# A change to a kernel

A Trainium2 kernel in raw Bass. Each change is traced through the code before it is run; then its result is given, and at the end why.

## The inputs

From the reference program:

~~~python
kernel_name = 'mk_cond_resid_d2_seqx_r4_2a4fdc'
~~~

The reference program's inputs, by name, type and shape:

~~~text
x: float32 [2, 1024, 256]
itok_B_0_2: int32 [2]
itok_B_0_15: int32 [2]
L0_cond_expert_wi: float32 [4, 256, 1024]
L0_cond_expert_wo: float32 [4, 1024, 256]
L0_cond_share_wi: float32 [3, 256, 1024]
L0_cond_share_wo: float32 [3, 1024, 256]
L0_cond_gate_vecs: float32 [3, 4]
L0_cond_gate_w1: float32 [1024, 256]
L0_cond_gate_w2: float32 [256, 4]
L1_cond_fc1_w: float32 [1024, 256]
L1_cond_fc1_b: float32 [1024]
L1_cond_fc2_w: float32 [192, 1024]
L1_cond_fc2_b: float32 [192]
L1_cond_experts_w: float32 [16, 64, 1024]
L1_cond_experts_b: float32 [16, 64]
~~~

## The kernel

This version passes the check below. Parts that the changes do not touch are left out, as marked.

~~~python
import concourse.bass as bass
from concourse import mybir
from contextlib import ExitStack
def residual_moe_program(nc, x, itok_gate, itok_part, expert_wi, expert_wo, share_wi, share_wo, gate_vecs,
                         gate_w1, gate_w2, fc1_w, fc1_b, fc2_w, fc2_b, experts_w, experts_b, out):
    f32 = mybir.dt.float32
    f32r = mybir.dt.float32r
    i32 = mybir.dt.int32
    ALU = mybir.AluOpType
    ACT = mybir.ActivationFunctionType
    AX = mybir.AxisListType
    P = 128
    B, S, D = x.shape
    F = share_wi.shape[2]
    SHARED = fc2_w.shape[0]
    NSH = share_wi.shape[0]
# ... lines 17 to 19 left out
    TB = S // T
    DK = D // P
    NF = F // P
    J = NF // 2
    SHARPNESS = 10.0
    REST = SHARED - P
    Q = 32
    NQ = P // Q
    DJ, SJ = D // Q, SHARED // Q
    PASSES = [(0, 0, "share", 0), (0, 1, "share", 0), (1, 0, "share", 1), (1, 1, "share", 1),
              (2, 0, "first", None), (3, 0, "second", None), (4, 0, "share", 2), (4, 1, "share", 2),
              (5, 1, "first", None), (6, 1, "second", None), (7, 0, "last", None), (7, 1, "last", None)]
    NP = len(PASSES)
    NS = J * NP
    FIRST_PASS = [0, 2, 4, 5, 6, 8, 9, 10]
    NSETS = len(FIRST_PASS)
    L1_SET = NSETS - 1
    L1_PASS = FIRST_PASS[L1_SET]
    L1_STEP = J * L1_PASS
    ROWS_PASS = L1_PASS + 1
    W_A11, W_A22, W_A12, W_S1, W_S2, W_S3, W_S4 = range(7)
    X_B11, X_B21, X_B22, X_T1, X_T2, X_T3, X_T4 = range(7)
    PRODUCTS = {"P1": (W_A11, X_B11, 0, True, False), "P2": (W_A12, X_B21, 0, False, True),
                "P6": (W_S2, X_T2, 1, True, True), "P7": (W_S3, X_T3, 1, True, False),
                "P4": (W_A22, X_T4, 1, False, True), "P5": (W_S1, X_T1, 2, True, False),
                "P3": (W_S4, X_B22, 2, False, True)}
    ORDER = ["P1", "P6", "P2", "P7", "P5", "P4", "P3"]
    BLOCK = {"11": (1, 0), "12": (1, 1), "21": (0, 0), "22": (0, 1)}
    USED = ["11", "21", "22", "12"]
    SUMS = ["U2", "U3", "22", "21", "12"]
# ... lines 50 to 56 stand in the diff
    X_STEP = [1, J, L1_STEP, L1_STEP + J]
    HOME = {"11": 0, "22": 0, "21": 1, "12": 2}
    def made_of(s):
        return ["11", "22", "21", "12"] if s else USED
    def up_count(s, name):
        return 4 + len(ORDER) * (s - 1) + ORDER.index(name) + 1 if s else 1 + USED.index(name)
    def sum_count(s, name):
        return len(SUMS) * (s - 1) + SUMS.index(name) + 1
# ... lines 65 to 75 left out
    with ctx:
# ... lines 77 to 98 left out
        gw1 = sb("gw1", [P, (1 + NSH) * DK, D])
# ... lines 100 to 103 left out
        gate_part = sb("gate_part", [P, B, D])
        gate_hid = sb("gate_hid", [P, DK, P])
        gate_token = sb("gate_token", [P, DK])
# ... lines 107 to 142 left out
        def x_of(q, op):
            b11, b21, _, b22 = x_home(q)
            t1, t2, t3, t4 = T_HOME[q]
            return {X_B11: b11, X_B21: b21, X_B22: b22, X_T1: t1, X_T2: t2, X_T3: t3, X_T4: t4}[op]
# ... lines 147 to 197 left out
        out_taken = [sem(f"out_taken{t}") for t in range(TB)]
        pair_step = sem("pair_step")
        pair_exp_done = sem("pair_exp_done")
        token_done = sem("token_done")
        gate_sums = [sem(f"gate_sums{b}") for b in range(B)]
# ... lines 203 to 205 left out
        gate_step = sem("gate_step")
# ... lines 207 to 214 left out
        GATE_STEPS = 5
        GATE_TERMS = (1 + NSH) * DK
        GATE_PASSES = [[0, 2, 5, 6], [1, 3, 7, 9]]
        UP_SPLIT = {J * (FIRST_PASS[m] - 1) + 1 + j: (m, j) for m in range(1, NSETS) for j in range(J)}
        DN_SPLIT = {J * (FIRST_PASS[m] - 1) + 2 + j: (m, j) for m in range(1, NSETS) for j in range(J)}
        UP_SPLIT.update({0: (0, 2), 1: (0, 3), 2: (0, 0)})
        UP_SPLIT[L1_STEP + 1] = UP_SPLIT.pop(L1_STEP)
# ... lines 222 to 228 left out
        def evacuated(t, p):
            return p + 1
        @block.sync
        def _(sp):
# ... lines 233 to 260 left out
            sp.dma_start(gw1[:, :, :], gate_w1.rearrange("(n p) d -> p n d", p=P)).then_inc(gw_loaded, 16)
# ... lines 262 to 266 left out
            col = lambda v: v.rearrange("(p a) -> p a", a=1)
            with nc.allow_non_contiguous_dma(reason="biases, one element a partition"):
                sp.dma_start(b1[:, :], fc1_b.rearrange("(f p) -> p f", p=P)).then_inc(bias_loaded, 16)
                for b in range(B):
# ... lines 271 to 274 left out
                    sp.dma_start(b2[:, b, 0:1], col(fc2_b[0:P])).then_inc(bias_loaded, 16)
                    sp.dma_start(b2[0:REST, b, 1:2], col(fc2_b[P:SHARED])).then_inc(bias_loaded, 16)
# ... lines 277 to 282 left out
            def source(m):
                p = FIRST_PASS[m]
                _, b, kind, i = PASSES[p]
                if kind == "share":
                    return share_wi[i], share_wo[i]
                return expert(["first", "second"].index(kind), b)
            def load_raw(j):
# ... lines 290 to 293 left out
                up = back[:, 0, :].rearrange("p (k n c) -> p k n c", k=DK, c=Q)
# ... lines 295 to 297 left out
                for q in range(NQ):
                    part = slice(q * Q, (q + 1) * Q)
                    if j == J:
                        src = experts_w[bass.ds(e_idx[1], 1), :, :]\
                            .rearrange("a (d i) (f q c) -> i (a d) f q c", i=Q, q=NQ, c=Q)
                        for d in range(DJ - SJ):
                            sp.dma_start(rows[part, :, d, :], src[:, d, :, q, :]).then_inc(raw_in[1], 16)
                        continue
                    for k in range(DK):
                        sp.dma_start(up[part, k, :, :], fc1_w[wide, k * P + q * Q:k * P + (q + 1) * Q]
                                     .rearrange("(n i) c -> i n c", i=Q)).then_inc(raw_in[0], 16)
                    for f in range(2):
                        cols = slice((2 * j + f) * P + q * Q, (2 * j + f) * P + (q + 1) * Q)
                        sp.dma_start(dn[part, f, 0:SJ, :], fc2_w[:, cols].rearrange("(d i) c -> i d c", i=Q))\
                            .then_inc(raw_in[1], 16)
                        sp.dma_start(dn[part, f, SJ:DJ, :], experts_w[bass.ds(e_idx[0], 1), :, cols]
# ... lines 314 to 330 left out
            def load_rows():
                sp.wait_ge(wd_ready, dn_count(L1_SET, 0))
# ... lines 333 to 341 left out
            def load_back(b, o):
# ... lines 343 to 349 left out
                elif b == 0 and o == 2:
                    sp.wait_ge(held_out[0], 16 * 6)
                    sp.wait_ge(held_out[1], 16 * 6)
                    sp.wait_ge(gate_sums[1], 6)
                elif b == 0:
                    sp.wait_ge(mix_step, 1 if o == 1 else 2)
                elif o == 0:
                    sp.wait_ge(mix_step, 3)
                elif o == 1:
                    sp.wait_ge(wu_ready, set_count(L1_SET, 1))
                elif o == 2:
# ... lines 361 to 365 left out
            def hold(p, t):
                _, b, _, i = PASSES[p]
                sp.wait_ge(out_taken[t], evacuated(t, p))
# ... lines 369 to 378 left out
            for it in range(NS):
                p, j = divmod(it, J)
                if j == 0 and p and PASSES[p - 1][2] == "share":
# ... lines 382 to 388 left out
                if it - 1 in UP_SPLIT and UP_SPLIT[it - 1][0] < L1_SET:
                    m, n = UP_SPLIT[it - 1]
                    sp.wait_ge(wu_ready, set_count(m, n))
                    if m + 1 < L1_SET:
# ... lines 393 to 395 left out
                if it - 1 in DN_SPLIT and DN_SPLIT[it - 1][0] < L1_SET:
                    m, n = DN_SPLIT[it - 1]
                    sp.wait_ge(wd_ready, dn_count(m, n))
                    if m + 1 < L1_SET:
# ... lines 400 to 425 left out
                if j == J - 1 and PASSES[p][2] == "share":
# ... lines 427 to 434 left out
        def _(pool):
            def weight_sums(m, j):
                a21, a11, a22, a12, s1, s2, s3, s4 = (stage_up[:, j, i, :] for i in range(8))
                before = 4 * (set_count(m, j) - 1)
                pool.wait_ge(up_loaded[j], 32 * (m + 1))
                pool.tensor_tensor(s1, a21, a22, ALU.add).then_inc(w_sums, 1)
                pool.tensor_tensor(s3, a11, a21, ALU.subtract).then_inc(w_sums, 1)
                pool.wait_ge(w_sums, before + 1)
                pool.tensor_tensor(s2, s1, a11, ALU.subtract).then_inc(w_sums, 1)
                pool.wait_ge(w_sums, before + 3)
                pool.tensor_tensor(s4, a12, s2, ALU.subtract).then_inc(w_sums, 1)
# ... lines 446 to 459 left out
            def x_sum(q, op):
                b11, b21, b12, b22 = x_home(q)
                t1, t2, t3, t4 = T_HOME[q]
                if q == 1:
                    pool.wait_ge(x_back, 4)
                elif op == X_T1:
                    pool.wait_ge(mix_step, max(mixed(q, 0), mixed(q, 2)))
                    if q == 2:
                        pool.wait_ge(x_out[0], 16 * 4)
                elif op == X_T4:
                    pool.wait_ge(mix_step, mixed(q, 1))
                else:
                    pool.wait_ge(mix_step, max(mixed(q, 2), mixed(q, 3)))
                    if q == 2:
                        pool.wait_ge(mix_step, 4)
                if op in (X_T2, X_T4):
                    pool.wait_ge(t_made[q], 1 if op == X_T2 else 2)
                dst, a, b = {X_T1: (t1, b12, b11), X_T2: (t2, b22, t1), X_T3: (t3, b22, b12), X_T4: (t4, b21, t2)}[op]
                pool.tensor_tensor(dst, a, b, ALU.subtract).then_inc(t_made[q], 1)
            def x_low(q, op):
                pool.wait_ge(xhi_done[q], X_MADE[q].index(op) + 1)
                pool.tensor_tensor(x_lo[:, X_BATCH[q], op, :], x_of(q, op), x_hi[:, X_BATCH[q], op, :].bitcast(f32),
                                   ALU.subtract).then_inc(x_ready_pool[q], 1)
            def x_as_whole():
                pool.wait_ge(x_ready_pool[1], len(LOW_POOL[1]))
                pool.wait_ge(x_ready[1], len(LOW_DVE[1]))
                for n, op in enumerate([X_B11, X_B21, X_B22]):
                    pool.tensor_tensor(back[:, n, :], x_hi[:, 0, op, :].bitcast(f32), x_lo[:, 0, op, :].bitcast(f32),
                                       ALU.add).then_inc(x_kept, 1)
            def mixture(b, o):
# ... lines 490 to 495 stand in the diff
            pool.wait_ge(ident_made, 2)
            pool.affine_select(out=ident[:, :], in_=ident[:, :], compare_op=ALU.not_equal, fill=1.0, base=0,
                               pattern=[[-1, P]], channel_multiplier=1).then_inc(ident_made, 1)
            weight_sums(0, 1)
            up_low(0, 1)
            down_low(0, 0)
            for j in (2, 3, 0):
                weight_sums(0, j)
            for it in range(NS):
                if it in UP_SPLIT:
                    if UP_SPLIT[it][0]:
                        weight_sums(*UP_SPLIT[it])
                    up_low(*UP_SPLIT[it])
                if it in DN_SPLIT:
                    down_low(*DN_SPLIT[it])
                if it in ROWS_SPLIT:
                    rows_low(ROWS_SPLIT[it])
                if it == 1:
                    for op in (X_T1, X_T2, X_T3, X_T4):
                        x_sum(1, op)
                if it == 2:
                    for op in LOW_POOL[1]:
                        x_low(1, op)
                if it == 6:
                    x_as_whole()
                if it in MIX:
                    mixture(0, MIX[it])
                if it == 30:
                    x_low(2, X_B11)
                if it == 32:
                    x_low(2, X_B21)
                if it == 34:
                    x_sum(2, X_T1)
                    x_low(2, X_T1)
                if it == 36:
                    x_sum(2, X_T2)
                    x_low(2, X_B22)
                if it == 37:
                    x_sum(2, X_T3)
# ... lines 535 to 549 stand in the diff
                    x_sum(3, X_T4)
                    x_low(3, X_B21)
                    x_low(3, X_T4)
        @block.tensor
        def _(pe):
            def product(ps, hi_w, lo_w, hi_m, lo_m, start, stop):
                pe.matmul(ps, hi_w, hi_m, start=start, stop=False, skip_group_check=True)
                pe.matmul(ps, hi_w, lo_m, start=False, stop=False, skip_group_check=True)
                return pe.matmul(ps, lo_w, hi_m, start=False, stop=stop, skip_group_check=True)
            def wait_x(q, op):
                if op in LOW_DVE[q]:
                    pe.wait_ge(x_ready[q], LOW_DVE[q].index(op) + 1)
                elif op in LOW_POOL[q]:
                    pe.wait_ge(x_ready_pool[q], LOW_POOL[q].index(op) + 1)
            def first(blk):
                c, t = BLOCK[blk]
                ps = [up_ps[0], up_ps[1], up_ps[2], aux_ps][USED.index(blk)]
                for k in range(DK):
                    w = 2 * k + c
                    b, op = [[(0, X_B11), (0, X_B21)], [(1, 0), (0, X_B22)]][t][k]
# ... lines 570 to 578 left out
            def up(s, name):
                if s >= NS:
                    return
                p, j = divmod(s, J)
                m, b, _, _ = PASSES[p]
                w, op, n, start, stop = PRODUCTS[name]
                if name == "P1":
                    if p == FIRST_PASS[m] or p == 1 and j == 0:
                        pe.wait_ge(wu_ready, set_count(m, j))
                    pe.wait_ge(hid_ready, made_count(s - 1, "22" if s > 1 else "11"))
                if name == "P6":
                    pe.wait_ge(hid_ready, made_count(s - 1, "21"))
                if name == "P5":
                    pe.wait_ge(hid_ready, made_count(s - 1, "12" if s > 1 else "22"))
                if name == "P2":
                    pe.wait_ge(p1_saved, s)
                if name == "P7":
                    pe.wait_ge(sum_done, sum_count(s, "U2"))
                if name == "P4":
                    pe.wait_ge(sum_done, sum_count(s, "U3"))
                if name == "P3":
                    pe.wait_ge(sum_done, sum_count(s, "22"))
                if s in X_STEP:
                    wait_x(X_STEP.index(s), op)
                product(up_ps[n][:, :], wu_hi[:, j, w, :], wu_lo[:, j, w, :], x_hi[:, b, op, :], x_lo[:, b, op, :],
                        start, stop).then_inc(up_done, 1)
            def down(s, blk, k):
                if s < 0:
                    return
                p, j = divmod(s, J)
                m = PASSES[p][0]
                c, t = BLOCK[blk]
                f = 2 * j + c
                if k == 0:
                    if blk == "11":
                        if p == FIRST_PASS[m]:
                            pe.wait_ge(wd_ready, dn_count(m, j))
                        if p == ROWS_PASS:
                            pe.wait_ge(rows_ready, j + 1)
                    pe.wait_ge(hid_ready, made_count(s, blk))
                    if j == 0 and p and blk in ("11", "22"):
                        pe.wait_ge(out_taken[t], evacuated(t, p - 1))
                if s == 0:
                    pe.wait_ge(t_made[0], 4 if (blk, k) == ("11", 1) else 3)
                cols = slice(k * P, (k + 1) * P)
                n = ring(s, blk)
                start = j == 0 and blk in ("11", "22")
                stop = j == J - 1 and blk in ("21", "12")
                mm = product(out_ps[t][k][:, :], wd_hi[:, f, cols], wd_lo[:, f, cols], hid_hi[:, n, :],
                             hid_lo[:, n, :], start, stop)
                if k == DK - 1:
                    mm.then_inc(down_done, 1)
            def last_operands(it):
                down(it, "11", 0)
                down(it, "11", 1)
                up(it + 1, "P1")
                down(it, "21", 0)
                down(it, "21", 1)
                up(it + 1, "P6")
                down(it, "22", 0)
                up(it + 1, "P2")
                down(it, "22", 1)
                up(it + 1, "P7")
                up(it + 1, "P5")
                down(it, "12", 0)
                up(it + 1, "P4")
                down(it, "12", 1)
                up(it + 1, "P3")
            def turn_x(t, k):
                for j in range(T // P):
                    if k == 0 and j % 2 == 0:
                        pe.wait_ge(x_loaded[2 * t + j // 2], 16)
                    mm = pe.transpose(out_ps[t][k][:, j * P:(j + 1) * P], nat_x[:, t, j, k * P:(k + 1) * P],
                                      ident[:, :])
                mm.then_inc(x_turned, 1)
            def turn_y(b, n):
                t, k = divmod(n, DK)
                pe.wait_ge(out_taken[t], evacuated(t, L1_PASS + b))
                if b or n:
# ... lines 658 to 664 left out
            def gate_first(b):
                pe.wait_ge(gate_sums[b], GATE_TERMS)
                if b:
                    pe.wait_ge(gate_exp_done, b)
                for half in range(DK):
                    mm = pe.matmul(aux_ps[:, half * P:(half + 1) * P], gate_part[:, b, half * P:(half + 1) * P],
                                   ones[:, :], start=True, stop=True)
                mm.then_inc(gate_up, 1)
# ... lines 673 to 695 left out
            for it in range(NS):
# ... lines 697 to 699 left out
                up(it + 1, "P1")
                if it == 40:
                    gate_second(1)
                down(it, "11", 0)
                up(it + 1, "P6")
                down(it, "11", 1)
                up(it + 1, "P2")
                down(it, "21", 0)
                up(it + 1, "P7")
                if it == 28:
                    gate_first(0)
                down(it, "21", 1)
                if it == 45:
                    turn_y(0, 0)
                if it == 46:
                    turn_y(0, 2)
                up(it + 1, "P5")
                down(it, "22", 0)
                up(it + 1, "P4")
                if it == 28:
                    gate_second(0)
                down(it, "22", 1)
                up(it + 1, "P3")
                if it == 39:
                    gate_first(1)
                if it == 45:
                    turn_y(0, 1)
                if it == 46:
                    turn_y(0, 3)
                down(it, "12", 0)
                if it == NS - 1:
                    turn_y(1, 0)
                down(it, "12", 1)
            for n in range(1, 4):
                turn_y(1, n)
        @block.scalar
        def _(act):
            def load_first():
                for k in range(DK):
                    act.dma_start(stage_up[:, 0, 2 * k:2 * k + 2, :],
                                  share_wi[0][k * P:(k + 1) * P, 0:2 * P].rearrange("p (f c) -> p f c", c=P))\
# ... lines 741 to 743 left out
            def save_p1(s):
                act.wait_ge(up_done, up_count(s, "P1"))
                if s > 1:
                    act.wait_ge(sum_done, sum_count(s - 1, "U2"))
                act.copy(p1_copy[:, :], up_ps[0][:, :]).then_inc(p1_saved, 1)
            def high(s, blk):
                c, _ = BLOCK[blk]
                f = 2 * (s % J) + c
                if s == 0:
                    act.wait_ge(up_done, up_count(0, blk))
                    src = [up_ps[0], up_ps[1], up_ps[2], aux_ps][USED.index(blk)][:, :]
                else:
                    if blk == "11":
                        act.wait_ge(up_done, up_count(s, "P2"))
                    else:
                        act.wait_ge(sum_done, sum_count(s, blk))
                    src = up_ps[HOME[blk]][:, :]
                if s >= L1_STEP:
                    g = s - L1_STEP
                    if g == 0 and blk == "11":
                        act.wait_ge(bias_loaded, 16 * (1 + 3 * B))
                    act.activation(src, src, ACT.Gelu, bias=b1[:, f:f + 1]).then_inc(gelu_done, 1)
                    act.wait_ge(gelu_done, 4 * g + made_of(s).index(blk) + 1)
                n = made_count(s, blk) - 1 - RING
                if n >= 0:
                    act.wait_ge(down_done, used_count(n // 4, made_of(n // 4)[n % 4]))
                dst = hid_hi[:, ring(s, blk), :]
                if s < L1_STEP:
                    act.activation(dst, src, ACT.Relu).then_inc(hi_done, 1)
                else:
                    act.copy(dst, src).then_inc(hi_done, 1)
            def up_high(m, j):
# ... lines 776 to 778 left out
                if m:
                    act.wait_ge(up_done, up_count(J * (FIRST_PASS[m] - 1) + j, "P3"))
# ... lines 781 to 793 left out
            def x_highs(q, *ops):
                for op in ops:
                    if op in (X_T1, X_T2, X_T3, X_T4):
                        act.wait_ge(t_made[q], 1 + [X_T1, X_T2, X_T3, X_T4].index(op))
                    elif q == 1:
                        act.wait_ge(x_back, 4)
                        act.wait_ge(up_done, 4)
                    else:
                        act.wait_ge(mix_step, mixed(q, {X_B11: 0, X_B21: 1, X_B22: 3}[op]))
                    act.copy(x_hi[:, X_BATCH[q], op, :], x_of(q, op)).then_inc(xhi_done[q], 1)
            def third(b, o):
                act.wait_ge(gate_step, GATE_STEPS * (b + 1))
                at = MIX_HOME[b][o][2]
                act.wait_ge(held_in[4 * b + o], 16 * 4)
                act.activation(at, at, ACT.Copy, scale=gate[:, b, 3:4]).then_inc(third_done, 1)
            def scaled(o):
                t, k = divmod(MIX_ORDER[1][o], DK)
                if o:
                    act.wait_ge(mix_step, 4 + o)
                act.wait_ge(out_taken[t], evacuated(t, GATE_PASSES[1][-1]))
                act.activation(aux_ps[:, :], mix[:, TB + t, k, :], ACT.Copy, scale=gate[:, 1, 0:1])\
                    .then_inc(scaled_done, 1)
            def take_out(p, t):
                _, b, kind, i = PASSES[p]
                s = J * p + J - 1
                act.wait_ge(down_done, used_count(s, "21" if t == 0 else "12"))
                if kind == "share":
                    if p:
                        act.wait_ge(held_out[t], 16 * (2 * i + b))
                    else:
                        act.wait_ge(x_ready[1], len(LOW_DVE[1]))
                        act.wait_ge(x_ready_pool[1], len(LOW_POOL[1]))
                        act.wait_ge(x_out[1], 16)
                    for c in range(B):
                        if t == 0 and p > GATE_PASSES[c][0]:
                            act.wait_ge(gate_sums[c], DK * sum(g < p for g in GATE_PASSES[c]))
                    for k in range(DK):
                        op = act.copy(spill[:, DK * t + k, :], out_ps[t][k][:, :])
                else:
                    if t == 0:
                        act.wait_ge(pair_step, 5 * B)
                    for k in range(DK):
                        op = act.activation(mix[:, TB * b + t, k, :], out_ps[t][k][:, :], ACT.Copy,
                                            scale=pair_w[:, b, 0:1])
                op.then_inc(out_taken[t], 1)
            def y_copy(b, n):
                t, k = divmod(n, DK)
                if b == 0 and n == 0:
                    act.wait_ge(wu_ready, set_count(L1_SET, J - 1))
# ... lines 843 to 848 left out
            def exp_of_logits(b):
                act.wait_ge(gate_step, GATE_STEPS * b + 2)
# ... lines 851 to 856 left out
            def first_high(n):
                t, k = divmod(n, DK)
                act.wait_ge(x_turned, n + 1)
                b, op = [(0, X_B11), (0, X_B21), (1, 0), (0, X_B22)][n]
# ... lines 861 to 869 left out
            first_high(3)
            up_high(0, 1)
            down_high(0, 0)
            high(0, "11")
            x_highs(0, X_T1, X_T2)
            high(0, "21")
            x_highs(0, X_T3, X_T4)
            high(0, "22")
# ... lines 878 to 898 stand in the diff
                    up_high(*UP_SPLIT[it])
                if s < NS:
                    high(s, "11")
                if it == 2:
                    act.wait_ge(pair_step, 2 * B)
                    for b in range(B):
                        act.activation(pair_exp[:, b, :], gv[:, b, :], ACT.Exp, scale=SHARPNESS,
# ... lines 906 to 911 stand in the diff
                    x_highs(1, X_T2, X_T1)
                if it == 28:
                    gate_relu(0)
                if it in MIX:
                    third(0, MIX[it])
                if it == 36:
                    x_highs(2, X_B22)
                if it == 37:
                    x_highs(2, X_T2)
                if it == 38:
                    x_highs(2, X_T3)
                if it == 40:
                    third(1, 1)
                if it == 41:
                    third(1, 2)
                if it == 42:
# ... lines 928 to 937 stand in the diff
                    high(s, "21")
                if it == 1:
                    x_highs(1, X_B11, X_B21, X_B22)
                if it == 2:
                    x_highs(1, X_T3, X_T4)
                if it == 28:
                    exp_of_logits(0)
                if it == 30:
                    x_highs(2, X_B11)
                if it == 32:
                    x_highs(2, X_B21)
                if it == 34:
                    x_highs(2, X_T1)
                if it == 39:
                    gate_relu(1)
                if it == 38:
                    x_highs(2, X_T4)
# ... lines 955 to 961 stand in the diff
                y_copy(1, n)
        @block.vector
        def _(dve):
            def total(s, name):
                if name == "U2":
                    dve.wait_ge(p1_saved, s)
                    dve.wait_ge(up_done, up_count(s, "P6"))
                    if s > 1:
                        dve.wait_ge(sum_done, sum_count(s - 1, "12"))
                    out_, ps, other = u2, up_ps[1], p1_copy
                elif name == "U3":
# ... lines 973 to 975 left out
                elif name == "22":
# ... lines 977 to 980 left out
                elif name == "21":
                    dve.wait_ge(up_done, up_count(s, "P4"))
                    out_, ps, other = up_ps[1], up_ps[1], u2
                else:
                    dve.wait_ge(up_done, up_count(s, "P3"))
                    out_, ps, other = up_ps[2], up_ps[2], u2
                dve.tensor_tensor(out_[:, :], ps[:, :], other[:, :], ALU.add).then_inc(sum_done, 1)
            def low(s, blk):
                dve.wait_ge(hi_done, made_count(s, blk))
                n = ring(s, blk)
                hi = hid_hi[:, n, :].bitcast(f32)
                src = up_ps[HOME[blk]] if s else [up_ps[0], up_ps[1], up_ps[2], aux_ps][USED.index(blk)]
                if s < L1_STEP:
                    dve.scalar_tensor_tensor(out=hid_lo[:, n, :], in0=src[:, :], scalar=0.0, in1=hi, op0=ALU.max,
                                             op1=ALU.subtract).then_inc(hid_ready, 1)
                else:
                    dve.tensor_tensor(hid_lo[:, n, :], src[:, :], hi, ALU.subtract).then_inc(hid_ready, 1)
            def take_out(p, t):
                _, b, kind, _ = PASSES[p]
                s = J * p + J - 1
                dve.wait_ge(down_done, used_count(s, "21" if t == 0 else "12"))
                if kind == "last" and b == 0 and t == 0:
                    dve.wait_ge(bias_loaded, 16 * (1 + 3 * B))
                for k in range(DK):
                    dst = mix[:, TB * b + t, k, :]
                    if kind == "second":
                        if k == 0:
                            dve.wait_ge(out_taken[t], evacuated(t, p - 1))
                        op = dve.scalar_tensor_tensor(out=dst, in0=out_ps[t][k][:, :], scalar=pair_w[:, b, 1:2],
                                                      in1=dst, op0=ALU.mult, op1=ALU.add)
                    else:
                        op = dve.scalar_tensor_tensor(out=dst, in0=out_ps[t][k][:, :], scalar=b2[:, b, k:k + 1],
                                                      in1=dst, op0=ALU.add, op1=ALU.add)
                op.then_inc(out_taken[t], 1)
            def pair_bias_steps():
# ... lines 1016 to 1019 left out
                dve.tensor_scalar(pair_bias[:, :], pair_max[:, :], -SHARPNESS, None, ALU.mult).then_inc(pair_step, B)
            def pair_weight_steps():
                dve.wait_ge(pair_exp_done, B)
                for b in range(B):
                    dve.tensor_reduce(pair_sum[:, b:b + 1], pair_exp[:, b, 0:4], AX.X, ALU.add)\
# ... lines 1025 to 1028 left out
                for b in range(B):
                    dve.tensor_scalar(pair_w[:, b, :], pair_exp[:, b, 4:6], pair_inv[:, b:b + 1], None, ALU.mult)\
                        .then_inc(pair_step, 1)
            def token():
                p = GATE_PASSES[1][-1]
                b = PASSES[p][1]
                dve.wait_ge(down_done, used_count(J * p + J - 1, "21"))
                dve.wait_ge(out_taken[0], evacuated(0, p - 1))
                for k in range(DK):
                    dve.scalar_tensor_tensor(out=gate_token[:, k:k + 1], in0=out_ps[0][k][:, 0:1],
                                             scalar=pair_w[:, b, 1:2], in1=mix[:, TB * b, k, 0:1], op0=ALU.mult,
# ... lines 1040 to 1058 stand in the diff
                    if count == 0:
                        op = dve.tensor_scalar(part, gw1[:, n, :], col, None, ALU.mult)
                    else:
                        dve.wait_ge(gate_sums[b], count)
                        op = dve.scalar_tensor_tensor(out=part, in0=gw1[:, n, :], scalar=col, in1=part,
                                                      op0=ALU.mult, op1=ALU.add)
                    op.then_inc(gate_sums[b], 1)
            def gate_maximum(b):
                dve.wait_ge(gate_logits, b + 1)
                dve.tensor_reduce(gate_max[:, b:b + 1], aux_ps[:, 0:4], AX.X, ALU.max).then_inc(gate_step, 1)
                dve.wait_ge(gate_step, GATE_STEPS * b + 1)
                dve.tensor_scalar(gate_bias[:, b:b + 1], gate_max[:, b:b + 1], -1.0, None, ALU.mult)\
                    .then_inc(gate_step, 1)
            def gate_softmax(b):
                dve.wait_ge(gate_exp_done, b + 1)
                dve.tensor_reduce(gate_sum[:, b:b + 1], gate_exp[:, b, :], AX.X, ALU.add).then_inc(gate_step, 1)
                dve.wait_ge(gate_step, GATE_STEPS * b + 3)
                dve.reciprocal(gate_inv[:, b:b + 1], gate_sum[:, b:b + 1]).then_inc(gate_step, 1)
                dve.wait_ge(gate_step, GATE_STEPS * b + 4)
                dve.tensor_scalar(gate[:, b, :], gate_exp[:, b, :], gate_inv[:, b:b + 1], None, ALU.mult)\
                    .then_inc(gate_step, 1)
            def mixture(b, o, *steps):
# ... lines 1081 to 1084 left out
                for step in steps:
                    if step == 1 and b == 0:
                        dve.wait_ge(part_done, n + 1)
                        if t == 1:
                            dve.wait_ge(out_taken[1], evacuated(1, 5))
                        dve.scalar_tensor_tensor(out=at, in0=at, scalar=gate[:, b, 0:1], in1=s2, op0=ALU.mult,
                                                 op1=ALU.add).then_inc(mix_part, 1)
                    elif step == 2 and b == 0:
                        dve.wait_ge(mix_part, 2 * n + 1)
                        dve.scalar_tensor_tensor(out=at, in0=s0, scalar=gate[:, b, 1:2], in1=at, op0=ALU.mult,
                                                 op1=ALU.add).then_inc(mix_part, 1)
                    elif b == 0:
                        dve.wait_ge(mix_part, 2 * n + 2)
                        dve.scalar_tensor_tensor(out=at, in0=s1, scalar=gate[:, b, 2:3], in1=at, op0=ALU.mult,
                                                 op1=ALU.add).then_inc(mix_step, 1)
                    elif step == 1:
                        dve.wait_ge(held_in[n], 16 * 4)
                        dve.wait_ge(scaled_done, o + 1)
                        dve.scalar_tensor_tensor(out=aux_ps[:, :], in0=s0, scalar=gate[:, b, 1:2], in1=aux_ps[:, :],
                                                 op0=ALU.mult, op1=ALU.add).then_inc(mix_part, 1)
                    elif step == 2:
                        dve.wait_ge(mix_part, 2 * n + 1)
                        dve.scalar_tensor_tensor(out=aux_ps[:, :], in0=s1, scalar=gate[:, b, 2:3], in1=aux_ps[:, :],
                                                 op0=ALU.mult, op1=ALU.add).then_inc(mix_part, 1)
                    else:
                        dve.wait_ge(mix_part, 2 * n + 2)
                        dve.wait_ge(part_done, n + 1)
                        dve.tensor_tensor(at, aux_ps[:, :], s2, ALU.add).then_inc(mix_step, 1)
# ... lines 1113 to 1117 left out
            def first_low(n):
                t, k = divmod(n, DK)
                b, op = [(0, X_B11), (0, X_B21), (1, 0), (0, X_B22)][n]
# ... lines 1121 to 1124 left out
            def first_sum(op):
                t1, t2, t3, t4 = T_HOME[0]
                if op == X_T1:
                    dve.wait_ge(raw_kept, 1)
                    dve.tensor_tensor(t1, x_raw[:, :], out_ps[0][0][:, :], ALU.subtract).then_inc(t_made[0], 1)
                elif op == X_T2:
                    dve.wait_ge(t_made[0], 1)
                    dve.tensor_tensor(t2, out_ps[1][1][:, :], t1, ALU.subtract).then_inc(t_made[0], 1)
                elif op == X_T3:
# ... lines 1134 to 1159 left out
            first_sum(X_T1)
            first_sum(X_T2)
            first_sum(X_T3)
            first_sum(X_T4)
            low(0, "11")
            x_lows(0, X_T1, X_T2)
            low(0, "21")
            x_lows(0, X_T3, X_T4)
            low(0, "22")
            for it in range(NS):
                p, j = divmod(it, J)
                s = it + 1
                if j == 0 and p - 1 in (5, 10):
                    take_out(p - 1, 1)
                if it == 40:
                    gate_maximum(1)
                if s < NS:
                    total(s, "U2")
                if it == 40:
                    gate_softmax(1)
                if it == 40:
                    take_out(9, 1)
                low(it, "12")
                if it == 28:
                    gate_terms(6)
                if s < L1_STEP:
                    low(s, "11")
                if it == 1:
                    pair_bias_steps()
                if it == 3:
# ... lines 1190 to 1196 stand in the diff
                    mixture(1, 2, 3)
                if s < NS:
                    total(s, "U3")
                    if s >= L1_STEP:
                        low(s, "11")
# ... lines 1202 to 1208 stand in the diff
                    mixture(1, 1, 3)
                if it == 42:
                    mixture(1, 3, 1)
                if s < NS:
# ... lines 1213 to 1225 stand in the diff
                if it == 28:
                    gate_maximum(0)
                if s < NS:
                    low(s, "21")
                if it == 28:
                    gate_softmax(0)
                if j == 0 and p - 1 in GATE_PASSES[0] + GATE_PASSES[1] and p - 1 not in (6, 9):
                    gate_terms(p - 1)
# ... lines 1234 to 1237 left out
                if it == 1:
                    x_lows(1, X_B11, X_B21, X_B22)
                if it == 2:
                    x_lows(1, X_T2, X_T1)
                if it in MIX:
                    mixture(0, MIX[it], 1, 2, 3)
                if it == 38:
                    x_lows(2, X_T3, X_T4)
                if it == 40:
                    mixture(1, 0, 3)
                if it == 41:
                    mixture(1, 2, 2)
                if it == 42:
                    mixture(1, 3, 3)
                    x_lows(3, X_T2, X_T3)
                if it in TURN_AT:
                    turn(TURN_AT.index(it))
            take_out(NP - 1, 1)
_INS = ['x', 'itok_B_0_2', 'itok_B_0_15', 'L0_cond_expert_wi', 'L0_cond_expert_wo', 'L0_cond_share_wi',
        'L0_cond_share_wo', 'L0_cond_gate_vecs', 'L0_cond_gate_w1', 'L0_cond_gate_w2', 'L1_cond_fc1_w',
        'L1_cond_fc1_b', 'L1_cond_fc2_w', 'L1_cond_fc2_b', 'L1_cond_experts_w', 'L1_cond_experts_b']
def kernel(**inputs):
    import numpy as _np
# ... lines 1261 to 1274 left out
~~~

## The check

Each version is built for the chip and then run in the instruction-level simulator with its race detector on. The run must end, and the outputs must be finite and agree with the reference within bounds. A version can fail by a data race, a semaphore race, a deadlock, NaN or inf, wrong values, a read of memory that it has not written, or a refusal by the build. The simulator fills memory that was never written with NaN and refuses most reads of bytes that still belong to an earlier tile.

## Change 1, to the kernel above

~~~diff
--- before.py
+++ after.py
@@ -50,7 +50,7 @@
     RING = 5
     X_BATCH = [0, 1, 0, 1]
     X_MADE = [[X_T1, X_T2, X_T3, X_T4], [X_B11, X_B21, X_B22, X_T2, X_T1, X_T3, X_T4],
-              [X_B11, X_B21, X_T1, X_B22, X_T2, X_T3, X_T4], [X_B11, X_T1, X_T2, X_T3, X_B21, X_B22, X_T4]]
+              [X_B11, X_B21, X_T1, X_B22, X_T2, X_T3, X_T4], [X_B11, X_T1, X_T2, X_T3, X_B22, X_B21, X_T4]]
     LOW_DVE = [[X_T1, X_T2, X_T3, X_T4], [X_B11, X_B21, X_B22, X_T2, X_T1], [X_T3, X_T4], [X_T2, X_T3, X_B22]]
     LOW_POOL = [[], [X_T3, X_T4], [X_B11, X_B21, X_T1, X_B22, X_T2],
                 [X_B11, X_T1, X_B21, X_T4]]
@@ -490,6 +490,13 @@
                 _, _, third, whole = MIX_HOME[b][o]
                 pool.wait_ge(third_done, 4 * b + o + 1)
                 pool.tensor_tensor(third, third, whole, ALU.add).then_inc(part_done, 1)
+            def last_terms():
+                part = gate_part[:, 1, :]
+                pool.wait_ge(token_done, DK)
+                for k in range(DK):
+                    pool.wait_ge(gate_sums[1], GATE_TERMS - DK + k)
+                    pool.scalar_tensor_tensor(out=part, in0=gw1[:, k, :], scalar=gate_token[:, k:k + 1], in1=part,
+                                              op0=ALU.mult, op1=ALU.add).then_inc(gate_sums[1], 1)
             pool.memset(zeros[:, :], 0.0).then_inc(zeros_made, 1)
             pool.memset(ones[:, :], 1.0).then_inc(ident_made, 1)
             pool.memset(ident[:, :], 0.0).then_inc(ident_made, 1)
@@ -535,15 +542,17 @@
                     x_low(2, X_T2)
                 if it == 38:
                     x_sum(2, X_T4)
+                if it == 39:
+                    last_terms()
                 if it == 40:
                     mixture(1, 0)
                     mixture(1, 1)
                 if it == 41:
+                    x_low(3, X_B11)
                     mixture(1, 2)
-                    x_low(3, X_B11)
+                    x_sum(3, X_T1)
                     mixture(1, 3)
                 if it == 42:
-                    x_sum(3, X_T1)
                     x_low(3, X_T1)
                     x_sum(3, X_T2)
                     x_sum(3, X_T3)
@@ -878,21 +887,21 @@
             for it in range(NS):
                 p, j = divmod(it, J)
                 s = it + 1
-                if s < NS:
+                if it < L1_STEP - 1 and s < NS:
+                    save_p1(s)
+                high(it, "12")
+                if it >= L1_STEP - 1 and s < NS:
                     save_p1(s)
                 if it == 40:
                     exp_of_logits(1)
-                high(it, "12")
                 if it == 40:
                     third(1, 0)
                     scaled(0)
                 if it == 41:
                     scaled(1)
                     x_highs(3, X_B11)
-                if it == 42:
-                    scaled(3)
                 if it == 43:
-                    x_highs(3, X_T4)
+                    x_highs(3, X_B21, X_T4)
                 if j == 0 and p and PASSES[p - 1][2] in ("share", "first"):
                     take_out(p - 1, 1)
                 if it in UP_SPLIT:
@@ -906,6 +915,8 @@
                                        bias=pair_bias[:, b:b + 1]).then_inc(pair_exp_done, 1)
                 if it in DN_SPLIT:
                     down_high(*DN_SPLIT[it])
+                if it == 42:
+                    scaled(3)
                 if it in ROWS_SPLIT:
                     rows_high(ROWS_SPLIT[it])
                 if it == 2:
@@ -928,10 +939,10 @@
                     x_highs(3, X_T1)
                 if j == J - 1 and PASSES[p][2] in ("share", "first"):
                     take_out(p, 0)
+                if s < NS:
+                    high(s, "22")
                 if it == 41:
                     scaled(2)
-                if s < NS:
-                    high(s, "22")
                 if it in (45, 46):
                     y_copy(0, 2 * (it - 45))
                 if s < NS:
@@ -955,7 +966,7 @@
                 if it == 41:
                     third(1, 3)
                 if it == 42:
-                    x_highs(3, X_T2, X_T3, X_B21, X_B22)
+                    x_highs(3, X_T2, X_T3, X_B22)
                 if it in (45, 46):
                     y_copy(0, 2 * (it - 45) + 1)
             for n in range(4):
@@ -1040,19 +1051,13 @@
                                              op1=ALU.add).then_inc(token_done, 1)
             def gate_terms(p):
                 _, b, kind, i = PASSES[p]
-                last = p == GATE_PASSES[1][-1]
-                if last:
-                    dve.wait_ge(token_done, DK)
-                else:
-                    dve.wait_ge(out_taken[0], evacuated(0, p))
+                dve.wait_ge(out_taken[0], evacuated(0, p))
                 if p == 0:
                     dve.wait_ge(gw_loaded, 32)
                 for k in range(DK):
                     count = DK * GATE_PASSES[b].index(p) + k
                     if kind == "share":
                         n, col = DK * (1 + i) + k, spill[:, k, 0:1]
-                    elif last:
-                        n, col = k, gate_token[:, k:k + 1]
                     else:
                         n, col = k, mix[:, TB * b, k, 0:1]
                     part = gate_part[:, b, :]
@@ -1190,7 +1195,6 @@
                     pair_weight_steps()
                 if it == 43:
                     x_lows(3, X_B22)
-                    take_out(10, 0)
                 if it == 41:
                     mixture(1, 1, 1, 2)
                 if it == 42:
@@ -1202,7 +1206,6 @@
                     total(s, "22")
                 if it == 39:
                     token()
-                    gate_terms(9)
                 if it == 40:
                     mixture(1, 0, 1)
                 if it == 41:
@@ -1213,13 +1216,13 @@
                     total(s, "21")
                 if it == 40:
                     mixture(1, 0, 2)
-                if it == 41:
-                    mixture(1, 2, 1)
                 if it == 42:
                     mixture(1, 3, 2)
                 if s < NS:
                     low(s, "22")
-                if j == J - 1 and PASSES[p][2] in ("second", "last") and p != 10:
+                if it == 41:
+                    mixture(1, 2, 1)
+                if j == J - 1 and PASSES[p][2] in ("second", "last"):
                     take_out(p, 0)
                 if s < NS:
                     total(s, "12")
~~~

### Trace

1. Hunks in order.
- `X_MADE[3]`: `X_B22` and `X_B21` swap, altering the counts waited for on `xhi_done[3]`.
- New Pool helper `last_terms`: reads `gw1`, `gate_token`, `gate_part[:, 1, :]`; waits on `token_done` and `gate_sums[1]`; increments `gate_sums[1]`.
- Pool loop: `last_terms()` at it 39; at 41 `x_low(3, X_B11)` precedes `mixture(1, 2)`, and `x_sum(3, X_T1)` precedes `mixture(1, 3)`.
- ACT: from it 39, `high(it, "12")` precedes `save_p1`. `scaled(3)` moves behind `high(43, "11")`, `scaled(2)` behind `high(42, "22")`. `X_B21` moves from the end of 42 to 43.
- DVE: `gate_terms` loses its `last` arm and `wait_ge(token_done, DK)`; `gate_terms(9)` goes; `mixture(1, 2, 1)` moves behind `low(42, "22")`; `take_out(10, 0)` moves later in 43.

2. `X_MADE[3]` is now B11, T1, T2, T3, B22, B21, T4. ACT makes B11 at 41, T1 in 42, then `x_highs(3, X_T2, X_T3, X_B22)`, then `x_highs(3, X_B21, X_T4)` at 43. Counts 1 to 7 agree with the list. Pool's `x_low(3, X_B21)` waits for 6, which follows B21's copy. The body of DVE's `x_lows` is left out, but under the same index rule B22 would need 5. The order closes.

3. Is the `gate_sums[1]` arithmetic right? D = 256 makes DK = 2, and the two-by-two blocks agree. NSH = 3 follows from shares 0, 1, 2, so `GATE_TERMS` = 8. DVE runs gate passes 1, 3, 7 for b = 1, with increments 1 to 6. Pool waits for 6, raises it to 7, waits for 7, raises it to 8. PE waits for 8 in `gate_first(1)`. `load_back` waits for 6, which DVE alone supplies. DVE adds nothing after 6, so the two producers are serialized by the wait for 6 and no semaphore race appears.

4. Are the new Pool operands legal and written? `gate_part`, `gw1` and `gate_token` come from `sb(...)`, so no PSUM operand reaches Pool. `token_done >= 2` covers both columns of `gate_token`. DVE's wait `gw_loaded, 32` precedes its first term, and `gate_sums[1] >= 6` carries that order to Pool. The second Pool term waits for the first to complete. Whether Pool takes `scalar_tensor_tensor` the Trainium skill does not say; a residual build risk remains, with no line showing a refusal.

5. Can `last_terms` block a cycle? `token` runs after `total(40, "22")` and waits for `used_count(39, "21")`. PE issues that down product before P5 of step 40, and `gate_first(1)` only after P3. Pool then does `mixture(1, 0)` at 40, whose ACT `third(1, 0)` follows the gate softmax. No circular wait appears.

6. ACT from it 39: `high(39, "12")` needs `sum_done` for step 39's "12" and an older ring slot. Its n is 4·39 + 3 − 5, the "22" product of step 38. Neither needs `save_p1(40)`. At it 40, `exp_of_logits(1)` still follows `save_p1(41)`, and DVE's `gate_maximum(1)` precedes U2. At it 47, s = NS, so no save is made. Closed.

7. Do the moved mixture pieces deadlock? `scaled(2)` waits for `mix_step` 6, from `mixture(1, 1, 3)` before `low(42, "22")`. ACT makes high "22" first, then `scaled(2)`; DVE does low "22", then `mixture(1, 2, 1)`. `scaled(3)` waits for 7, which DVE produces at the start of 42 after Pool's `mixture(1, 2)`. That needs `third_done` 7 from ACT at 41. `scaled(3)` precedes high "22", while DVE's `mixture(1, 3, 1)` follows total "22". All progress.

8. Pool at 41: `x_low(3, X_B11)` needs ACT's copy of B11 at 41, which needs an already issued mixture. `x_sum(3, X_T1)` needs blocks 0 and 2. The moved T1 agrees with the list that makes T1 second, but `mixed` and `MIX_ORDER` are left out. DVE's `mixture(1, 3)` does not precede T1 in the list, so no printed cycle exists.

9. `take_out(10, 0)`: J = 4, so it = 43 gives j = 3 and p = 10. It still runs once, after `low(44, "22")`. PE needs its count only when `down(44, "11", 0)` begins. Closed.

10. The removed DVE block carried a wait. `token` at it 39 reads `mix[:, TB * b, k, 0:1]` with b = 1. Later in 39 DVE runs `take_out(9, 0)`, which writes `dst = mix[:, TB * b + t, k, :]` with t = 0. Those are the same bytes of column 0. Before, `dve.wait_ge(token_done, DK)` lay between them. Is another order left?

11. Waits between them on DVE: `total(40, "21")` on P4; `low(40, "22")` on `hi_done`; `take_out` on `down_done` and `out_taken[0] >= 9`. P4 waits for `sum_done` of U3, issued before `token`. High "22" waits for total "22", also before `token`. The down count is for step 39, and `out_taken` 9 comes from ACT's pass 8. None of these follows completion of `token`. Pool's wait on `token_done` leads to `gate_first(1)`, which feeds nothing back to DVE before `take_out(9, 0)`.

12. Does queue order suffice for a read followed by a write on one engine? The Trainium skill's VectorE page describes a drain, but says the drain does not make a same-engine read-after-write safe; it does not settle the reverse case for this check. The code treats the reverse case as needing a wait. `total(s, "U2")` waits for `sum_count(s - 1, "12")` on DVE's own semaphore, where the only overlap left is the previous "12" reading `u2`, which U2 overwrites. The `mix` pair is the same kind and has lost its semaphore order.

13. Weighing: the counts, new operands and reordered producers close. The first fault met is the unordered `token` read against the `take_out(9, 0)` write of `mix`, at it 39. It exists on every schedule by semaphores, although queue order could satisfy a detector that accepts in-order write-after-read. The forecast is a data race, with real uncertainty on that point; the Pool operation's legality ranks second.

Verdict before the run: it fails with a data race (chance of passing: 45 in 100).

### Result

The version was refused by the build.

~~~text
ValueError: I-1247: Engine Pool is invalid for TensorScalarPtr instruction. Must be DVE. A scalar_tensor_tensor runs only on the Vector engine (DVE), and the compiler refuses the program. Use nc.vector.scalar_tensor_tensor
  line 1275, in kernel: residual_moe_program(nc, *args)
  line 434, in residual_moe_program: @block.gpsimd
  line 546, in _: last_terms()
  line 498, in last_terms: pool.scalar_tensor_tensor(out=part, in0=gw1[:, k, :], scalar=gate_token[:, k:k + 1], in1=part,
~~~

## Trying a fix

I-1247 says that `scalar_tensor_tensor`, built as TensorScalarPtr, runs only on DVE. Change 1 added it to Pool in `last_terms`, called at it 39. Step 4 left this open as a build risk. A repair can supply product and sum on engines that take them while keeping both off DVE. `third` already scales in place on ACT by a [P, 1] column, and Pool already adds with `tensor_tensor`. So ACT scales `gw1[:, k, :]` by `gate_token`, raises `token_done` from 2 to 4, and Pool adds. These two rows of `gw1` have no later printed reader. The change also dropped DVE's wait on `token_done` between the read of `mix` in `token` and the write in `take_out(9, 0)`; that wait returns before the write.

~~~diff
--- before.py
+++ after.py
@@ -493,9 +493,8 @@
             def last_terms():
                 part = gate_part[:, 1, :]
-                pool.wait_ge(token_done, DK)
+                pool.wait_ge(token_done, 2 * DK)
                 for k in range(DK):
                     pool.wait_ge(gate_sums[1], GATE_TERMS - DK + k)
-                    pool.scalar_tensor_tensor(out=part, in0=gw1[:, k, :], scalar=gate_token[:, k:k + 1], in1=part,
-                                              op0=ALU.mult, op1=ALU.add).then_inc(gate_sums[1], 1)
+                    pool.tensor_tensor(part, part, gw1[:, k, :], ALU.add).then_inc(gate_sums[1], 1)
             pool.memset(zeros[:, :], 0.0).then_inc(zeros_made, 1)
             pool.memset(ones[:, :], 1.0).then_inc(ident_made, 1)
@@ -961,4 +960,8 @@
                     x_highs(2, X_T1)
                 if it == 39:
+                    act.wait_ge(token_done, DK)
+                    for k in range(DK):
+                        act.activation(gw1[:, k, :], gw1[:, k, :], ACT.Copy, scale=gate_token[:, k:k + 1])\
+                            .then_inc(token_done, 1)
                     gate_relu(1)
                 if it == 38:
@@ -1018,4 +1021,6 @@
                         if k == 0:
                             dve.wait_ge(out_taken[t], evacuated(t, p - 1))
+                            if t == 0 and p == GATE_PASSES[1][-1]:
+                                dve.wait_ge(token_done, DK)
                         op = dve.scalar_tensor_tensor(out=dst, in0=out_ps[t][k][:, :], scalar=pair_w[:, b, 1:2],
                                                       in1=dst, op0=ALU.mult, op1=ALU.add)
~~~

No Pool `scalar_tensor_tensor` is left. ACT's increments follow its wait for 2, so DVE's wait for 2 stays safe and Pool's wait for 4 covers both products. ACT scales after high "21" of step 40, when DVE has already issued `token`, and before `gate_relu(1)`, so no cycle shows. The batch 0 reads of `gw1` ended before its softmax. The risks are a left-out use of `gw1` and a fault in the reordered mixture or x pieces that the refusal hid. Chance of passing: 77 in 100.

The patched version passed the check.

The pass confirms that the refusal is gone: ACT scales, Pool only adds. It settles nothing about the chip. The product moves to ACT, not Pool, so part of the intended offload goes elsewhere. "no later printed reader" needs an exception: `last_terms` itself reads both rows. That no left-out line uses `gw1` was a guess. The new wait in `take_out(9, 0)` restores order, but no run showed that it was needed.

## Why change 1 failed

The deciding rule comes from the message: "A scalar_tensor_tensor runs only on the Vector engine (DVE)". The build stops at the first such call in `last_terms`, so operands and counts play no part. Before the change every printed `scalar_tensor_tensor` was issued as `dve.scalar_tensor_tensor`, the last gate terms included, while the printed Pool code used `tensor_tensor`, `memset` and `affine_select`.

On a chip. The build refuses this version, so no program exists and nothing reaches a chip.

The trace in hindsight. Step 4 met the deciding line and let it go with "a residual build risk remains, with no line showing a refusal." It checked operand memories and left the instruction's engine open; step 13 then ranked that second. The printed code gave a hint, since all its `scalar_tensor_tensor` calls were on DVE and the change made the first one on Pool; a hint only, not proof of the rule.

Steps 10 to 12 preferred a race between the `token()` read of `mix` and the later `take_out(9, 0)` write, both on DVE. No run shows that pair: the build stopped first. The patched version has `dve.wait_ge(token_done, DK)` between them, now inside `take_out`, so its pass does not settle the suspicion. Step 12's appeal to `total(s, "U2")` shows a wait in the code, not a rule of the checker.

Step 6 likely names the wrong ring product; the body of `made_count` is left out. By the step's own sum, 4·39 + 3 − 5 is 154, so `made_of(38)[2]` is "21", not "22". Its conclusion stands, since PE issues that product at it 38, before any product of step 40, and so it does not need `save_p1(40)`.

To carry over. When a change moves an operation to another engine, settle first whether that engine accepts the instruction itself, apart from its operands; a `scalar_tensor_tensor` moved from DVE to Pool is refused by the build.
